# A change to a kernel

A Trainium2 kernel in Tile. Each change is traced through the code before it is run; then its result is given, and at the end why.

## The inputs

The reference program's inputs, by name, type and shape:

~~~text
x: float32 [4, 128, 96, 96]
L0_conv_in_proj_w: float32 [512, 32]
L0_conv_in_proj_b: float32 [512]
L0_conv_dw_w: float32 [256, 1, 5]
L0_conv_ssm_in_w: float32 [32, 256]
L0_conv_ssm_delta_w: float32 [32, 256]
L0_conv_ssm_delta_b: float32 [32]
L0_conv_ssm_b_w: float32 [32, 256]
L0_conv_ssm_b_b: float32 [32]
L0_conv_ssm_c_w: float32 [32, 256]
L0_conv_ssm_c_b: float32 [32]
L0_conv_ssm_d: float32 [32]
L0_conv_ssm_out_w: float32 [256, 32]
L0_conv_mix_w: float32 [256, 64]
L0_conv_mix_b: float32 [256]
L0_conv_out_proj_w: float32 [128, 256]
L0_conv_out_proj_b: float32 [128]
L0_conv_fuse_w: float32 [128, 512]
L0_conv_fuse_b: float32 [128]
~~~

## The kernel

This version passes the check below. Parts that the changes do not touch are left out, as marked.

~~~python
from contextlib import ExitStack
import concourse.bass as bass
import concourse.tile as tile
from concourse import mybir
from concourse._compat import with_exitstack
from concourse.masks import make_identity
F32 = mybir.dt.float32
I32 = mybir.dt.int32
AF = mybir.ActivationFunctionType
ALU = mybir.AluOpType
P = 128
B, DIM, HH, WW = 4, 128, 96, 96
L = HH * WW
HID, MH, K = 256, 32, 5
GN_GROUPS, GN_EPS = 32, 1e-5
DMIN, DMAX = 0.999, 0.9999
MID, HALF = 0.99945, 0.00044998
PAD = K // 2
R = 4
LN = 16
NS = HH // LN
N = LN * WW // R
M = WW // R
LAG = 6
UB = 8
NP = NS * R
TURN = (1, 2, 3, 0)
PLANES = (1, 2, 0, 3)
# ... lines 29 to 38 left out
):
    nc = tc.nc
    wp = ctx.enter_context(tc.tile_pool(name="weights", bufs=1))
    big = ctx.enter_context(tc.tile_pool(name="big", bufs=1))
    sp = ctx.enter_context(tc.tile_pool(name="stats", bufs=2))
    ps = ctx.enter_context(tc.tile_pool(name="psum", bufs=1, space=bass.MemoryType.PSUM))
    dp = ctx.enter_context(tc.tile_pool(name="kept", bufs=1, space=bass.MemoryType.DRAM))
    acc = big.tile([P, R, HH, M], F32, name="acc")
    accf = acc.rearrange("p r h m -> p (r h m)")
    x_in = [big.tile([P, R, N + 1], F32, name=f"x_in{s}") for s in range(2)]
# ... lines 49 to 54 left out
    for ph, (b, order, dirs) in enumerate(phases):
        for st in range(NS):
            for k, p in enumerate(TURN):
                for s in range(2):
                    units.append(
# ... lines 60 to 72 left out
    NU = len(units)
    psum = ps.tile([P, 8, 512], F32, name="psum")
    SSM, TAPS, PROJ = 0, 0, (4, 5)
    FRONT = (7, 6, 2, 3)
    def bank(i):
        return psum[:, i, :]
    def mm(o, col, lhsT, rhs, start, stop):
        r = slice(32 * col, 32 * col + 32)
        return nc.tensor.matmul(o[r, : rhs.shape[-1]], lhsT, rhs, start=start, stop=stop,
                                skip_group_check=True)
    rp = ctx.enter_context(tc.tile_pool(name="shared", bufs=1))
    def shared():
        return rp.tile([P, 6 * (N + 1)], F32, tag="shared", name="shared")
    opening = shared()
    w_out_fuse, id32 = opening[:, : 16 * P], opening[:, 17 * P : 17 * P + 32]
    gmean = wp.tile([P, P], F32, name="gmean")
    gmeans = (gmean, opening[:, 16 * P : 17 * P])
    per = DIM // GN_GROUPS
# ... lines 91 to 103 left out
    gmask = wp.tile([P, 4], F32, name="gmask")
# ... lines 105 to 115 left out
    SC = 384
    NSC = L // SC
    stats, free = {}, [FRONT[1]]
    def stats_of(b):
        if b not in stats:
            stats[b] = sp.tile([P, NSC, 6], F32, tag="bn", bufs=1, name=f"bn_{b}")
        return stats[b]
    def product(o, lhsT, rhs):
        for c in range(4):
            mm(o, c, lhsT[:, 32 * c : 32 * c + 32], rhs, True, True)
    def stats_first(b):
        mv = sp.tile([P, 2], F32, tag="mv", name=f"mv_{b}")
# ... lines 128 to 131 left out
        mean = sp.tile([P, 1], F32, tag="mean", name=f"mean_{b}")
        nc.vector.tensor_copy(mean, pm[:, 0:1])
        dev = sp.tile([P, 1], F32, tag="dev", name=f"dev_{b}")
        nc.vector.tensor_sub(dev, mv[:, 0:1], mean)
        ex = sp.tile([P, 1], F32, tag="ex", name=f"ex_{b}")
        nc.vector.scalar_tensor_tensor(ex, dev, dev, mv[:, 1:2], ALU.mult, ALU.add)
        gm4 = sp.tile([P, 4], F32, tag="gm4", name=f"gm4_{b}")
        nc.vector.tensor_scalar_mul(gm4, gmask, mean)
# ... lines 140 to 143 left out
        var = sp.tile([P, 2], F32, tag="var", name=f"var_{b}")
        nc.vector.tensor_scalar_add(var, pv[:, 0:2], GN_EPS)
        inv = sp.tile([P, 2], F32, tag="inv", name=f"inv_{b}")
        std = sp.tile([P, 2], F32, tag="err", name="std")
# ... lines 148 to 151 left out
        wns = sp.tile([P, 2, P], F32, tag="wn", name=f"wn_{b}")
# ... lines 153 to 155 left out
        bn = sp.tile([P, 8], F32, tag="bnorm", name=f"bnorm_{b}")
# ... lines 157 to 160 left out
        for g in range(4):
            for q in range(R):
                mm(pb[:, 4 + g : 5 + g], q, wn[0:32, 32 * g : 32 * g + 32], mean[0:32, :], True, True)
        nc.vector.tensor_sub(bn, b_in, pb[:, 0:8])
        nc.vector.tensor_scalar_mul(bn[:, 2:4], bn[:, 2:4], 0.5)
    def stats_finish(b):
        mv, mean, dev, ex, gm4, var, inv, err, wns, bn = (
            sp.tile([P] + shape, F32, tag=tag, name=f"{tag}_{b}")
# ... lines 169 to 174 left out
        def newton():
            nc.gpsimd.tensor_mul(err, inv, inv)
            nc.gpsimd.tensor_mul(err, err, var)
            nc.gpsimd.tensor_scalar(err, err, -0.5, 1.5, ALU.mult, ALU.add)
            nc.gpsimd.tensor_mul(inv, inv, err)
        def gather():
            nc.vector.bn_aggr(mv, stats[b].rearrange("p c s -> p (c s)"))
        def means():
            product(pm[:, 0:1], gmean, mv[:, 0:1])
        def spreads():
            nc.vector.tensor_copy(mean, pm[:, 0:1])
            nc.vector.tensor_scalar(dev, mv[:, 0:1], mean, None, ALU.subtract)
            nc.vector.tensor_scalar(ex, dev, dev, mv[:, 1:2], ALU.mult, ALU.add)
            nc.gpsimd.tensor_scalar(gm4, gmask, mean, None, ALU.mult)
        def variances():
            product(pm[:, 0:1], gmean, ex)
        def guess():
            nc.vector.tensor_scalar_add(var, pm[:, 0:1], GN_EPS)
            bits = inv.bitcast(I32)
            nc.vector.tensor_single_scalar(bits, var.bitcast(I32), 1, ALU.logical_shift_right)
            nc.vector.tensor_scalar(bits, bits, -1.0, float(0x5F3759DF), ALU.mult, ALU.add)
        def scale_w():
            nc.vector.tensor_scalar(err, inv, inv, var, ALU.mult, ALU.mult)
            nc.vector.tensor_scalar(err, err, -0.5, 1.5, ALU.mult, ALU.add)
            nc.vector.tensor_scalar(inv, inv, err, None, ALU.mult)
            nc.vector.tensor_scalar_mul(wn, w_in[:, 0, :], inv)
        def roll():
            for e in range(2):
                nc.sync.dma_start(wns[half(e), 1, :], wns[half(1 - e), 0, :])
        def biases():
            product(pm[:, 0:4], wn, gm4)
        def finish():
            nc.vector.tensor_sub(bn[:, 0:4], b_in[:, 0:4], pm[:, 0:4])
            nc.gpsimd.tensor_scalar(bn[:, 2:4], bn[:, 2:4], 0.5, None, ALU.mult)
            stats[b] = (wns, bn)
            roll()
# ... lines 211 to 221 left out
    def half(s):
        return slice(64 * s, 64 * s + 64)
    def fresh(step):
        return step * UB < NU and step % NS < NS // 2
    def load_front(step, s, r, q):
        if fresh(step):
            un = units[step * UB + s]
            nc.sync.dma_start(
                x_in[s][r, q, :], xs[un["b"], un["lay"], r, q, bass.ds(un["st"] * N, N + 1)]
            )
    def gate_at(un):
        return (un["p"] + PAD) % R, (un["p"] + PAD) // R
    def mirror(n):
        if n % NP < NP // 2:
            return None
        st, k = divmod(n % NP, R)
        return (NS - 1 - st) * R + TURN.index(R - 1 - TURN[k])
    def load_gate(i):
        if i < NU and mirror(i // 2) is None:
            un = units[i]
            q, _ = gate_at(un)
            nc.sync.dma_start(
                x_in[un["s"]][half(1 - un["s"]), q, :],
                xs[un["b"], un["lay"], half(1 - un["s"]), q, bass.ds(un["st"] * N, N + 1)],
            )
    def load(src, name, queue=nc.sync):
        t = wp.tile(list(src.shape), F32, tag=name, name=name)
        queue.dma_start(t, src)
        return t
    def load_x(chunks):
        for c, n in chunks:
            nc.sync.dma_start(accf[:, bass.ds(c * SC, n * SC)], xr[b0, :, bass.ds(c * SC, n * SC)])
            for e in range(c, c + n):
                nc.vector.bn_stats(stats_of(b0)[:, e, :], accf[:, bass.ts(e, SC)])
    b0 = phases[0][0]
    mid = wp.tile([P, 1], F32, name="mid")
    nc.gpsimd.memset(mid, MID)
    turned = wp.tile([P, 3], F32, name="turned")
    first_table = turned[:, 0:1]
    nc.gpsimd.memset(first_table, 1.0)
    nc.scalar.activation(first_table, first_table, AF.Sqrt)
# ... lines 263 to 282 left out
    def less_of(p):
        return 1 if p < 2 else 0
    def alone(p):
        return p in (0, R - 1)
    def less_rows(s, p):
        low = 64 * ((less_of(p) + s + 1) % 2)
        return slice(low, low + 64)
    band = wp.tile([P, 2, R, 4, 32], F32, name="band")
    less = wp.tile([P, R // 2, 4, 32], F32, name="less")
    w_fin = wp.tile([P, 4, 2, P], F32, name="w_fin")
    b_fin = wp.tile([P, 1], F32, name="b_fin")
# ... lines 294 to 317 left out
    wk = ctx.enter_context(tc.tile_pool(name="work", bufs=2))
    gates = [wk.tile([P, 2, 2, N], F32, tag=f"gate{e}", bufs=1, name=f"gate{e}") for e in range(2)]
    kept = [
        [dp.tile([P, 2, 2, N], F32, tag=f"kept{e}_{m}", name=f"kept{e}_{m}") for m in range(NP // 2)]
# ... lines 322 to 330 left out
    def chunks_of(t):
        return chunk_plan.get(t, [])
    def load_chunks(t):
        ahead = chunks_of(t - 1) + chunks_of(t) + chunks_of(t + 1)
        for b, c in ahead:
            if (b, c) not in loaded and len(chunks) < 3:
                loaded.add((b, c))
                chunks[b, c] = wk.tile([P, SC], F32, tag="xs", bufs=3, name=f"xs_{b}_{c}")
                nc.sync.dma_start(chunks[b, c], xr[b, :, bass.ts(c, SC)])
    loaded = set()
    def stats_chunks(t):
        for b, c in chunks_of(t):
            if (b, c) not in chunks:
                load_chunks(t)
            nc.vector.bn_stats(stats_of(b)[:, c, :], chunks.pop((b, c)))
    sils = {}
    def new_sil(of):
        return sil_tile(of).rearrange("p j g s n -> p s j g n")
    def sil_tile(of):
        return wk.tile([P, 2, 4, 2, N + 1], F32, tag="sil", name=f"sil_{of}")
    kept_sil = [dp.tile([2, P, 2, 2, N + 1], F32, tag=f"sil{e}", name=f"sil{e}") for e in range(2)]
    kept_front = [dp.tile([R, P, 2, N + 1], F32, tag=f"front{e}", name=f"front{e}") for e in range(2)]
    def front(i, banks, half=False):
        for _ in front_parts(i, banks, half):
            pass
    def front_parts(i, banks, half=False):
        step, g = divmod(i, R)
        if g == 0:
            sils[step] = new_sil(step)
        yield from compute_front(step, g, banks, half)
        after_front(step, g)
        if g == R - 1:
            keep_lone(step)
    SETS = (slice(1, 3), slice(0, R, 3))
    def mirrored(i):
        step, g = divmod(i, R)
        if step * UB >= NU or fresh(step):
            return
        st = step % NS
        if st in (NS // 2, NS // 2 + 1):
            sils[step] = sils[step - 1 - 2 * (st - NS // 2)]
        elif g < 3:
            load_silu(step, g + 1)
    def load_planes(step, h):
        for s in range(2):
            load_front(step, s, half(s), SETS[h])
    def new_front(i, banks):
        step, f = divmod(i, R)
        if f == 0:
            sils[step] = new_sil(step)
            lone[step] = lone_tile(step)
        def one(s, j):
            q = R - 1 - PLANES[f] if s else PLANES[f]
            a = slice(64 * s + 32 * j, 64 * s + 32 * j + 32)
            nc.tensor.matmul(
                bank(banks[2 * j + s])[:, : N + 1], stats[units[step * UB]["b"]][0][a, s, :], x_in[s][a, q, :],
                start=True, stop=True,
            )
        return one
    def new_silu(i, banks, streams=(0, 1)):
        step, f = divmod(i, R)
        bn = stats[units[step * UB]["b"]][1]
        for s in streams:
            q = R - 1 - PLANES[f] if s else PLANES[f]
            nc.scalar.activation(
                sils[step][:, s, 1, q, :], bank(banks[2 + s])[:, : N + 1], AF.Silu, bias=bn[:, 1:2]
            )
    def stage_of(step, f):
        return lone[step][:, (slice(0, 2), slice(2, 4), slice(0, 5, 4), slice(3, 6, 2))[f], :]
    def new_stage(i, banks):
        step, f = divmod(i, R)
        bn, sil, stage, q = stats[units[step * UB]["b"]][1], sils[step], stage_of(step, f), PLANES[f]
        nc.scalar.activation(
            stage, psum[:, banks[0] : banks[0] + 2, : N + 1], AF.Silu, bias=bn[:, 0:1]
        )
        if step % NS == 0:
            nc.scalar.activation(stage[:, q // 2, 0:1], mid, AF.Copy, scale=0.0)
            nc.gpsimd.memset(sil[:, q // 2, 1, min(q, R - 1 - q), 0:1], 0.0)
        for m in range(4):
            nc.sync.dma_start(sil[32 * q : 32 * q + 32, :, 0, m, :], stage[32 * m : 32 * m + 32, :, :])
    def new_rest(i):
        step, f = divmod(i, R)
        st, stage, e = step % NS, stage_of(step, f), step // NS % 2
        if st < NS // 2 - 1 and f % 2:
            load_planes(step + 1, f // 2)
        if st == 0:
            nc.sync.dma_start(kept_front[e][PLANES[f]], stage)
            if f == R - 1 - (e == 0):
                keep_silu(step, 0)
        elif st == 1 and f == 0:
            keep_silu(step - 1, 1)
    def whole_front(i, banks, stage_first=False):
        one = new_front(i, banks)
        for s, j in ((0, 1), (1, 1), (0, 0), (1, 0)):
            one(s, j)
        if stage_first:
            new_stage(i, banks)
        new_silu(i, banks, (1, 0) if stage_first else (0, 1))
        if not stage_first:
            new_stage(i, banks)
        new_rest(i)
    def edges(step, g, j, engine):
        sil = sils[step]
        if j == 0:
            for s in range(2):
                engine.memset(sil[64 * s : 64 * s + 64, s, 0, g, 0:1], 0.0)
        elif g < 2:
            engine.memset(sil[:, :, 1, g, 0:1], 0.0)
    def after_front(step, g):
        if g == R - 1:
            for s in range(2):
                load_front(step + 1, s, slice(64 * s, 64 * s + 32), slice(0, R))
        for s in range(2):
            load_front(step + 1, s, slice(64 * s + 32, 64 * s + 64), slice(g, g + 1))
    def keep_silu(step, h):
        e = step // NS % 2
        nc.sync.dma_start(kept_sil[e][h], planes_of(step, h))
        if step == 0:
            for g in (2 * h, 2 * h + 1):
                nc.sync.dma_start(by_group(kept_front[e], g), quarter(step, g))
    def planes_of(step, h):
        return sils[step][:, :, 1, SETS[h], :].rearrange("p s g n -> p g s n")
    def quarter(step, g):
        return sils[step][32 * g : 32 * g + 32, :, 0].rearrange("c s m n -> c m s n")
    def by_group(t, g):
        return t[g].rearrange("(m c) s n -> c m s n", m=4)
    def load_silu(step, g):
        e = step // NS % 2
        if g == 0:
            sils[step] = new_sil(step)
        if g % 2 == 0:
            nc.sync.dma_start(planes_of(step, g // 2), kept_sil[e][g // 2])
        nc.sync.dma_start(quarter(step, g), by_group(kept_front[e], g))
    def in_proj(step, g, s, j, bk):
        for c in range(4):
            in_proj_tile(step, g, s, j, bk, c)
    def in_proj_tile(step, g, s, j, bk, c):
        wn = stats[units[step * UB]["b"]][0]
        r = slice(64 * s + 32 * j, 64 * s + 32 * j + 32)
        m, q = (c, g) if j else (g, R - 1 - c if s else c)
        mm(bank(bk), c, wn[r, s, 32 * m : 32 * m + 32], x_in[s][r, q, :], True, True)
    def silu(step, g, s, j, bk):
        bn = stats[units[step * UB]["b"]][1]
        nc.scalar.activation(
            sils[step][:, s, j, g, :],
            bank(bk)[:, : N + 1],
            AF.Silu,
            bias=bn[:, 1:2] if j else bn[:, 4 + g : 5 + g],
        )
    def silu_both(step, g, j, b0):
        bn = stats[units[step * UB]["b"]][1]
        nc.scalar.activation(
            sils[step][:, :, j, g, :],
            psum[:, b0 : b0 + 2, : N + 1],
            AF.Silu,
            bias=bn[:, 1:2] if j else bn[:, 4 + g : 5 + g],
        )
    def compute_front(step, g, banks, half=False):
        parts = [(s, j) for s in range(2) for j in range(2)]
        for s, j in parts:
            in_proj(step, g, s, j, banks[2 * s + j])
        yield
        for s, j in parts:
            silu(step, g, s, j, banks[2 * s + j])
            if half and (s, j) == (0, 1):
                yield
    def gate(bi, s, j, to):
        un = units[bi]
        q, off = gate_at(un)
        r = slice(64 * (1 - s) + 32 * j, 64 * (1 - s) + 32 * j + 32)
        nc.tensor.matmul(bank(to)[:, :N], stats[un["b"]][0][r, s, :], x_in[s][r, q, off : off + N],
                         start=True, stop=True)
    def gate_tile(n, s, j, to, c):
        un = units[2 * n + s]
        q, off = gate_at(un)
        r = slice(64 * (1 - s) + 32 * j, 64 * (1 - s) + 32 * j + 32)
        mm(bank(to), c, stats[un["b"]][0][r, s, bass.ts(c, 32)], x_in[s][r, q, off : off + N],
           True, True)
    turning = (6, 0, 2)
    def ssm(bi, s):
        k = bi - NU + 8 + s
        return turning[k % 3] if bi >= NU - 8 else SSM + 2 * s
    def out_of(bi, s, j):
        z = tbs[bi]
        r = slice(64 * j + 32 * s, 64 * j + 32 * s + 32)
        nc.tensor.matmul(bank(ssm(bi, s) + j)[:, :N], w_so[r, bass.ts(j, P)], z[r, :],
                         start=(bi, s) not in seeded, stop=True, skip_group_check=True)
    def out_tile(bi, s, j, c):
        r = slice(64 * j + 32 * s, 64 * j + 32 * s + 32)
        mm(bank(ssm(bi, s) + j), c, w_so[r, bass.ds(j * P + 32 * c, 32)], tbs[bi][r, :], False, True)
    seeded = set()
    def under(bi, s):
        seeded.add((bi, s))
        nc.scalar.copy(psum[:, ssm(bi, s) : ssm(bi, s) + 2, :N], us[bi][:, s])
    def tanh_one(n, to, s, j, bk):
        bn = stats[units[2 * n]["b"]][1]
        nc.scalar.activation(
            to[:, s, j, :], bank(bk)[:, :N], AF.Tanh, bias=bn[:, 2 + j : 3 + j], scale=0.5
        )
    def tanh_into(n, to, j, source):
        bn = stats[units[2 * n]["b"]][1]
        nc.scalar.activation(to, source, AF.Tanh, bias=bn[:, 2 + j : 3 + j], scale=0.5)
    def keep(n):
        return kept[n // NP % 2][n % NP]
    old_gates = {}
    def tile_of(n):
        return gates[n % 2]
    def load_kept(n):
        m = mirror(n)
        if n % NP < 2 and 1 < n < NU // 2:
            nc.sync.dma_start(tile_of(n), kept[n // NP % 2][n % NP])
        if n < NU // 2 - R and m is not None:
            nc.sync.dma_start(tile_of(n), kept[n // NP % 2][m])
    def load_last(t):
        n = NU // 2 - R
        if t == n:
            lasts.append(sil_tile("last").rearrange("p j (e s) i n -> p (j e) s i n", s=2))
        for e in ((0, 1), (), (2,), (3,))[t - n]:
            old_gates[n + e] = lasts[0][:, e, :, :, :N]
            nc.sync.dma_start(old_gates[n + e], kept[n // NP % 2][mirror(n + e)])
    lasts = []
    def gating(bi, s):
        v = units[bi + s]["v"] = us[bi][:, s]
        m = mirror(bi // 2)
        if m is None:
            g = tile_of(bi // 2)[:, s]
        else:
            g = old_gates.get(bi // 2, tile_of(bi // 2))[:, 1 - s, :, ::-1]
        pz = psum[:, ssm(bi, s) : ssm(bi, s) + 2, :N]
        if (bi, s) not in seeded:
            nc.vector.tensor_add(pz, pz, v)
        nc.vector.scalar_tensor_tensor(v, g, 1.0, pz, ALU.add, ALU.mult)
    us = {}
    def columns(step, sil, k):
        if fresh(step):
            return sil[..., k : k + N]
        return sil[..., 1 - k : 1 - k + N][..., ::-1]
    def blocks(step):
        return [sils[step][:, s if fresh(step) else 1 - s, 0] for s in range(2)]
    def conv(i, banks, alone=False, streams=(0, 1)):
        step, p = units[i]["step"], units[i]["p"]
        sil, k, b0 = blocks(step), less_of(p), min(banks)
        for s in streams:
            for g in range(4):
                mm(bank(b0 + s), g, band[:, s, p, g, :], columns(step, sil[s][:, g, :], 1 - k),
                   True, alone)
    def rich(un):
        step, st, p = un["step"], un["st"], un["p"]
        if step in (0, 1, 4) or st == NS - 1:
            return False
        return p == (2 if fresh(step) else 1)
    edge_sil = [
        [dp.tile([2, P, 2, N + 1], F32, tag=f"edge{e}_{st}", name=f"edge{e}_{st}") for st in range(NS // 2)]
        for e in range(2)
    ]
    lone = {}
    def edge_of(step):
        st = step % NS
        st = st if fresh(step) else NS - 1 - st
        e = step // NS % 2
        return edge_sil[e][st] if st or step < NS else kept_front[e][0::3]
    def keep_lone(step):
        for e, r in enumerate((slice(0, 32), slice(96, P))):
            for s in range(2):
                nc.sync.dma_start(
                    edge_of(step)[e][:, s, :].rearrange("(g c) n -> c g n", g=4), sils[step][r, s, 0, :, :]
                )
    def lone_tile(step):
        if step % NS in (0, 2) and step > 1:
            t = shared()
        else:
            t = wk.tile([P, 6 * (N + 1)], F32, tag="lone", bufs=1, name=f"lone_{step}")
        return t.rearrange("p (a n) -> p a n", n=N + 1)
    def load_lone(step):
        lone[step] = lone_tile(step)
        for e in range(2):
            nc.sync.dma_start(stage_of(step, 2 + e), edge_of(step)[e])
    def add_lone(i, banks):
        step, p = units[i]["step"], units[i]["p"]
        k = less_of(p) if alone(p) else 1 - less_of(p)
        if fresh(step):
            slots = {0: slice(0, None, 5), 2: slice(2, 0, -1), 3: slice(3, 5)}[p]
        else:
            slots = {0: slice(4, 2, -1), 1: slice(1, 3), 3: slice(5, None, -5)}[p]
        slots = lone[step][:, slots]
        nc.vector.scalar_tensor_tensor(
            us[i][:, :, 0, :],
            columns(step, slots, k),
            w_edge[:, 1 - k : 2 - k],
            psum[:, banks[0] : banks[0] + 2, :N],
            ALU.mult,
            ALU.add,
        )
    def conv_less(i, banks, copy=True):
        step, p = units[i]["step"], units[i]["p"]
        sil, k, b0 = blocks(step), less_of(p), min(banks)
        for g in range(4):
            for s in range(2):
                r = less_rows(s, p)
                mm(bank(b0 + s), g, less[r, p - 1, g, :], columns(step, sil[s][r, g, :], k),
                   False, True)
        if copy:
            copy_u(i, banks)
    def conv_half(i, banks, turn):
        step, p = units[i]["step"], units[i]["p"]
        sil, k, b0 = blocks(step), less_of(p), min(banks)
        for g in range(4):
            for s in range(2):
                r = less_rows(1 - s if turn else s, p)
                w = band[r, s, p, g, :] if turn else less[r, p - 1, g, :]
                at = columns(step, sil[s][r, g, :], 1 - k if turn else k)
                mm(bank(b0 + s), g, w, at, not turn, bool(turn))
    def copy_u(i, banks):
        b0 = min(banks)
        if banks == PROJ:
            for s in range(2):
                nc.scalar.copy(us[i][:, s, 0, :], bank(b0 + s)[:, :N])
        else:
            nc.scalar.copy(us[i][:, :, 0, :], psum[:, b0 : b0 + 2, :N])
    def less_both(i, banks):
        step, p = units[i]["step"], units[i]["p"]
        sil, k = blocks(step), less_of(p)
        for g in range(4):
            for s in range(2):
                r = less_rows(s, p)
                mm(bank(banks[s]), g, less[r, p - 1, g, :], columns(step, sil[s][r, g, :], k), False, True)
    def new_u(i):
        us[i] = wk.tile([P, 2, 2, N], F32, tag="u", bufs=LAG + 2, name=f"u_{units[i]['id']}")
    def taps(i, ks, first=None):
        un = units[i]
        step = un["step"]
        sil = sils[step][:, :, 1] if fresh(step) else sils[step][:, ::-1, 1, ::-1]
        part = psum[:, TAPS : TAPS + 2, :N]
        for k in ks:
            off, q = divmod(un["p"] + k, R)
            src = columns(step, sil[:, :, q, :], off)
            if k == 0 and first:
                first.tensor_scalar_mul(part, src, w_tap[:, 0:1])
            elif k == 0:
                nc.scalar.activation(part, src, AF.Copy, scale=w_tap[:, 0:1])
            else:
                nc.vector.scalar_tensor_tensor(
                    us[i][:, :, 1, :] if k == K - 1 else part,
                    src,
                    w_tap[:, k : k + 1],
                    part,
                    ALU.mult,
                    ALU.add,
                )
    scans, tbs, tms = {}, {}, {}
    qb, qc, qa, qs = (slice(MH * i, MH * (i + 1)) for i in range(4))
    def proj(i, banks, apart=False, between=None):
        step, p = units[i]["step"], units[i]["p"]
        if step not in scans:
            t0 = wk.tile([P, N, R], F32, tag="t0", name=f"t0_{step}")
            scans[step] = t0.rearrange("p n r -> p r n")
        ta = scans[step]
        tb = tbs[i] = wk.tile([P, N], F32, tag="t1", bufs=LAG, name=f"t1_{units[i]['id']}")
        turns = [(e, j) for j in ((1, 0) if i else (0, 1)) for e in range(2)]
        apart = apart or not i
        for e, j in sorted(turns) if apart and i else turns:
            if i == 0 and (e, j) == (0, 0):
                first = front_parts(R, (5, 4, 2, 3), half=True)
                next(first)
                next(first)
                first_tap(2)
                for _ in first:
                    pass
            for c, cols in enumerate(((qb, qb, qa, qa), (qs, qs, qc, qc))[e]):
                first, end = (j == 0, j == 1) if apart else (j == 1, j == 0)
                mm(bank(banks[e]), c, w_proj[:, j, cols], us[i][:, c % 2, j, :], first, end)
        pa, pb = (bank(bk)[:, :N] for bk in banks)
        tm = tms[i] = wk.tile([P, N], F32, tag="tm", bufs=1, name=f"tm_{units[i]['id']}")
        nc.scalar.activation(tm, pa, AF.Tanh, bias=b_proj[:, 0:1])
        if between:
            between()
        nc.scalar.copy(tb[0:64, :], pb[0:64, :])
        by_scalar = i == NU - 2
        if by_scalar:
            nc.scalar.activation(
                ta[64:P, p, :], tm[64:P, :], AF.Identity, bias=mid[64:P, :], scale=HALF
            )
        nc.scalar.activation(tb[64:P, :], pb[64:P, :], AF.Tanh, bias=b_proj[64:P, 1:2])
        if not by_scalar:
            nc.gpsimd.tensor_scalar(*decay(i))
        nc.gpsimd.tensor_mul(ta[0:64, p, :], tb[0:64, :], tm[0:64, :])
    def decay(i):
        a = scans[units[i]["step"]][64:P, units[i]["p"], :]
        return (a, tms[i][64:P, :], HALF, MID, ALU.mult, ALU.add)
    def scale_s(i):
        s = tbs[i][0:64, :]
        nc.scalar.activation(s, s, AF.Copy, scale=d_sb[0:64, 0:1])
    def first_tap(i):
        if i < NU:
            taps(i, range(1))
    def scan(step, part, cut=N // 2):
        ta = scans[step]
        seq = ta.rearrange("p r n -> p (n r)")
        r = slice(R * cut, R * N) if part else slice(0, R * cut)
        if part:
            init = ta[64:P, R - 1, cut - 1 : cut]
        elif units[step * UB]["st"] == 0:
# ... lines 733 to 735 left out
        nc.vector.tensor_tensor_scan(
            seq[64:P, r], seq[64:P, r], seq[0:64, r], init, ALU.mult, ALU.add
        )
    def outputs(i, copy=nc.gpsimd.tensor_copy, engine=nc.gpsimd, r=slice(0, N)):
        ta, tb, p = scans[units[i]["step"]], tbs[i], units[i]["p"]
        engine.tensor_mul(ta[0:64, p, r], tb[64:P, r], ta[64:P, p, r])
        engine.tensor_add(tb[0:64, r], ta[0:64, p, r], tb[0:64, r])
        if copy:
            copy(tb[64:P, :], tb[0:64, :])
    done, reload = [], []
    def planes(t, at):
        r, lines = at
        return t.rearrange("p (r h m) -> p r h m", r=R, m=M)[:, r, lines, :]
    def send():
        for b, at in done:
            nc.sync.dma_start(planes(out[b], at), planes(accf, at))
            if b + 1 < B:
                reload.append((b + 1, at))
        done.clear()
    def with_bias(bu):
        return bu["order"] == "H" and bu["st"] >= NS // 2
    def accumulate(bu, bk, adder=nc.gpsimd, last=False):
        b, s, p, st = bu["b"], bu["s"], bu["p"], bu["st"]
        py = bank(bk)
        direct, biased = last and (s == 1 or bu["order"] == "H"), with_bias(bu)
        for j in range(2):
            for c in range(4):
                mm(py, c, w_fin[:, bu["dir"], j, 32 * c : 32 * c + 32], bu["v"][:, j, :],
                   j == 0, j == 1)
        y = py[:, :N]
        if not direct:
            ys = wk.tile([P, N], F32, tag="ys", bufs=4, name=f"ys_{bu['id']}")
            if biased:
                nc.scalar.activation(ys, y, AF.Identity, bias=b_fin)
            else:
                nc.scalar.copy(ys, y)
            y = ys
        if s == 1:
# ... lines 774 to 779 left out
        else:
            part = acc[:, p, bass.ts(st, LN), :]
            y = y.rearrange("p (h m) -> p h m", m=M)
        def add():
            if direct and biased:
                adder.scalar_tensor_tensor(part, y, b_fin, part, ALU.add, ALU.add)
            else:
                adder.tensor_add(part, y, part)
            k = TURN.index(bu["p"])
            if bu["order"] == "H" and bu["st"] >= NS // 2:
                lines = bass.ts(st, LN)
                if b + 1 == B and bu["st"] == NS - 1 and k > 1:
                    done.append((b, (slice(p, p + 1), lines)))
                elif k == 1:
                    done.append((b, (slice(1, 3), lines)))
                elif k == 3:
                    done.append((b, (slice(0, R, 3), lines)))
        return add
    later = {}
    def piece(t, place):
        later.pop((t % NP, place), lambda: None)()
    waiting, held = [], []
    def recurrence(t):
        i, k = 2 * t, t % R
        if k < 2 and 0 <= t // R - 1 < NU // UB:
            cut = N // 2
            for e in range(2):
                if rich(units[2 * (t - k + e)]):
                    cut = N * (3 if e else 1) // 4
            scan(t // R - 1, k, cut)
        if 0 <= i - 10 < NU:
            outputs(i - 10)
    def head_banks(t):
        return PROJ if t % 2 or t >= LAG else FRONT[1::-1]
    early = [None]
    def pair(t):
        i = 2 * t
        banks = head_banks(t)
        if t == R:
            load_lone(1)
        if t:
            new_u(i)
            taps(i, range(1, K))
            single = alone(units[i]["p"])
            conv(i, banks, single)
            if single:
                add_lone(i, banks)
            else:
                conv_less(i, banks, False)
                if t < R:
                    for s in range(2):
                        nc.vector.tensor_copy(us[i][:, s, 0, :], bank(min(banks) + s)[:, :N])
                else:
                    nc.scalar.copy(us[i][:, :, 0, :], psum[:, min(banks) : min(banks) + 2, :N])
            first_tap(i + 2)
            spots = FRONT if banks == PROJ else (5, 4, 2, 3)
            if t < R:
                front(t + R, spots)
            if t >= R:
                whole_front(t + R, (4, 5, 2, 3) if banks != PROJ else (6, 7, 2, 3))
        recurrence(t)
        stats_chunks(t)
        load_chunks(t + 2)
        proj(i, banks)
        n, s = divmod(t, 2)
        if n < 2:
            for j in range(2):
                gate(2 * n, s, j, 2 + j)
            for j in range(2):
                tanh_one(n, tile_of(n), s, j, 2 + j)
            load_gate(2 * n + s + UB)
        if t < 2:
            keep_silu(0, t)
        if t > 3:
            nc.sync.dma_start(keep(t - 4), tile_of(t - 4))
        if t > 0:
            s = tbs[i - 2][0:64, :]
            nc.gpsimd.tensor_scalar(s, s, d_sb[0:64, 0:1], None, ALU.mult)
    def pair_on(t):
        i, k, n, end = 2 * t, t % R, t - LAG, NU // 2
        bi, last = 2 * n, t == end - 1
        late = n > 1 and (n - 1) % (NP * 2) == 0
        un = units[i]
        single, trio = alone(un["p"]), rich(un)
        step, g = divmod(t + R, R)
        ahead, gated = t + R + 1, None
        if ahead * 2 >= NU or not fresh(ahead // R):
            ahead = None
        if mirror(n + 1) is None and (n + 1) % NP > 1:
            gated = n + 1
            to = tile_of(gated)
        elif t % NP in (17, 18) and t + LAG + 1 < end:
            gated = t + LAG + 1
            shift = t % NP - 17
            if shift == 0:
                early[0] = shared()[:, : 5 * N].rearrange("p (e n) -> p e n", n=N)
            to = early[0]
        banks, w = (6, 7), PROJ
        adder = (nc.vector, True) if last else ()
        mirrored(t + R)
        if k == 0 and un["st"] in (NS // 2, NS // 2 + 1):
            lone[un["step"]] = lone[un["step"] - 1 - 2 * (un["st"] - NS // 2)]
        elif k == 0 and un["st"] == NS - 1:
            load_lone(un["step"])
        def add_next(bk):
            return accumulate(waiting.pop(0), bk, *adder) if n else None
        def settle(add, wait=False):
            if add:
                held.append(add) if late or wait else add()
        ahead_of = not single and not trio and not last
        first = add_next(2) if ahead_of else None
        if trio:
            conv_half(i, banks, 0)
            nc.scalar.copy(turned[:, 0:2], psum[:, banks[0] : banks[0] + 2, 0])
        if n:
            under(bi, 1)
        if trio:
            first = add_next(w[0])
        if k in (1, 3) or late:
            for b, at in reload:
                nc.sync.dma_start(planes(accf, at), planes(xr[b], at))
            reload.clear()
        if t < end - 2:
            send()
        new_u(i)
        taps(i, range(1, K))
        split = single and n and not last
        if trio:
            conv_half(i, banks, 1)
        else:
            conv(i, banks, single, (0,) if split else (0, 1))
        if split:
            first = add_next(w[0])
            conv(i, banks, single, (1,))
        if not n:
            whole_front(t + R, (4, 5, 2, 3), True)
        if single or trio:
            add_lone(i, banks)
        if k == 0 and rich(units[i + 2]):
            nc.gpsimd.tensor_copy(turned[:, 2:3], us[i][:, 1, 1, 0:1])
        recurrence(t)
        piece(t, 0)
        stats_chunks(t)
        if t + 2 < end:
            load_chunks(t + 2)
        for add in held:
            add()
        held.clear()
        settle(first if ahead_of or split or trio else add_next(w[0]))
        if not (single or trio):
            conv_less(i, banks, False)
        if n:
            under(bi, 0)
        if not (single or trio):
            copy_u(i, banks)
        settle(add_next(w[1]), k == R - 1 and not last)
        spots = (6, 7, 4, 5)
        if ahead is not None:
            one = new_front(ahead, spots)
        def gate_of(s, j, bk):
            if gated is not None:
                gate(2 * gated, s, j, bk)
            elif ahead is not None:
                one(1 - s, j)
        gate_of(1, 1, 4)
        out_of(bi, 1, 1)
        out_of(bi, 0, 0)
        out_of(bi, 0, 1)
        out_of(bi, 1, 0)
        gate_of(1, 0, 7)
        gate_of(0, 0, 6)
        gate_of(0, 1, 5)
        piece(t, 1)
        for s in range(2):
            gating(bi, s)
            if s == 0 and gated is not None:
                for x, y in ((1, 4), (0, 5)):
                    if gated % NP > 1:
                        tanh_one(gated, to, x, 1, y)
                    else:
                        spot = to[:, (1 - x - shift) % 5]
                        tanh_into(gated, spot, 1, bank(y)[:, :N])
                        nc.sync.dma_start(keep(gated)[:, x, 1], spot)
            elif s == 0 and ahead is not None:
                new_silu(ahead, spots)
        piece(t, 2)
        first_tap(i + 2)
        if gated is not None:
            if gated % NP > 1:
                both = to[:, :, 0]
            else:
                spot = 2 - shift
                both = to[:, spot : spot + 2]
            tanh_into(gated, both, 0, psum[:, 6:8, :N])
        if un["order"] == "V" and un["b"] + 1 < B and un["st"] == NS - 1 and k == R - 1:
            later.update(stats_finish(un["b"] + 1))
        if gated is not None:
            for s in range(2):
                load_gate(2 * gated + s + UB)
        for m in {14: (10,), 15: (10,), 19: (7, 8)}.get(t % NP, ()):
            for s in range(2):
                load_gate(2 * (t + m) + s)
        if gated is not None:
            if gated % NP > 1:
                nc.sync.dma_start(keep(gated), to)
            else:
                nc.sync.dma_start(keep(gated)[:, :, 0], both)
        if ahead is not None:
            new_stage(ahead, spots)
        load_kept(n + 2)
        if ahead is not None:
            new_rest(ahead)
        if t % NP in (9, 10) and un["step"] // NS < 2 * B - 1:
            load_planes((un["step"] // NS + 1) * NS, t % NP - 9)
        if last:
            for s in range(2):
                under(bi + 2, s)
            outputs(i - 8, None)
        proj(i, PROJ, True)
        if last:
            for add in held:
                add()
            held.clear()
        scale_s(i - 2)
        waiting.extend(units[bi : bi + 2])
        if t >= end - 4:
            load_last(t)
# ... lines 1007 to 1010 left out
    def tail():
        first, end = NU // 2 - LAG, NU // 2
        wait = []
        def ssm_out(n):
            for s in range(2):
                for j in range(2):
                    out_of(2 * n, s, j)
        def z_copy(n):
            nc.scalar.copy(tbs[2 * n][64:P, :], tbs[2 * n][0:64, :])
        def gate_units(n):
            for s in range(2):
                gating(2 * n, s)
                under(2 * n + 2, s)
        def product(n, s, bk):
            if s == 0:
                accumulate(units[2 * n], bk)()
            else:
                wait.append(accumulate(units[2 * n + 1], bk, nc.vector, True))
        def add():
            wait.pop(0)()
            send()
# ... lines 1032 to 1035 left out
        scale_s(NU - 2)
        for part in range(2):
            scan(NU // UB - 1, part)
            outputs(2 * first + 4, None, r=bass.ts(part, N // 2))
        ssm_out(first + 1)
        outputs(2 * first + 8, None)
        for held_add in adds:
            held_add()
        gate_units(first + 1)
        outputs(2 * first + 6, None, nc.vector)
        outputs(2 * first + 10, None)
        product(first, 0, 4)
        product(first, 1, 5)
        z_copy(first + 2)
        product(first + 1, 0, 4)
        add()
        ssm_out(first + 2)
        for n in range(first + 2, end - 1):
            gate_units(n)
            z_copy(n + 1)
            product(n - 1, 1, 5)
            add()
            product(n, 0, 4)
            ssm_out(n + 1)
        send()
        last = 2 * (end - 1)
        half = N // 2
        for s in range(2):
            bu = units[last + s]
            v = us[last][:, s]
            g = old_gates[last // 2][:, 1 - s, :, ::-1]
            for e in range(2):
                r = bass.ts(e, half)
                pz = psum[:, ssm(last, s) : ssm(last, s) + 2, r]
                nc.vector.scalar_tensor_tensor(v[:, :, r], g[:, :, r], 1.0, pz, ALU.add, ALU.mult)
        spots = iter((5, 4, 2, 3, 7, 6))
        for i, s, e in ((-2, 1, 0), (-1, 0, 0), (-1, 0, 1), (-2, 1, 1), (-1, 1, 0), (-1, 1, 1)):
            i += NU // 2
            bu = units[2 * i + s]
            r = bass.ts(e, half)
            py = bank(next(spots))
            for j in range(2):
                for c in range(4):
                    mm(py, c, w_fin[:, bu["dir"], j, 32 * c : 32 * c + 32], us[2 * i][:, s, j, r],
                       j == 0, j == 1)
            y = py[:, :half]
            lines = bu["st"] * LN + e * LN // 2
            if s:
                lines = HH - lines - LN // 2
                y = y[:, ::-1]
            r = R - 1 - bu["p"] if s else bu["p"]
            part = acc[:, r, bass.ds(lines, LN // 2), :]
            y = y.rearrange("p (h m) -> p h m", m=M)
            if not with_bias(bu):
                nc.vector.tensor_add(part, y, part)
            else:
                nc.vector.scalar_tensor_tensor(part, y, b_fin, part, ALU.add, ALU.add)
            if s and bu["end"]:
                at = slice(r, r + 1), bass.ds(lines, LN // 2)
            elif e:
                at = slice(r, r + 1), bass.ts(NS - 1 - bu["st"] if s else bu["st"], LN)
            else:
                continue
            nc.sync.dma_start(planes(out[bu["b"]], at), planes(accf, at))
    def start():
        def filler(n):
            nc.tensor.matmul(
                bank(7)[:, :n], accf[:, bass.ds(10 * SC, P)], accf[:, bass.ds(10 * SC, n)],
                start=True, stop=True,
            )
        def outer(d, i, copy):
            for j in range(2):
                nc.tensor.matmul(
                    bank(i)[:, bass.ts(j, P)], w_out[:, bass.ts(j, P)], w_fuse[:, d, :],
                    start=True, stop=True,
                )
            copy(w_of[:, d].rearrange("p j c -> p (j c)"), bank(i)[:, : 2 * P])
        def inner(ds, i):
            for n, (d, j) in enumerate((d, j) for d in ds for j in range(2)):
                nc.tensor.matmul(
                    bank(i)[:, bass.ts(n, P)], w_mix[:, j, :], w_of[:, d, j, :],
                    start=n == 0, stop=True, skip_group_check=True,
                )
            to = w_fin[:, ds[0] : ds[-1] + 1].rearrange("p d j c -> p (d j c)")
            nc.vector.tensor_scalar_mul(to, bank(i), 0.5)
        last_stats = stats_of(b0)
        pieces = stats_first(b0)
        for n in (512, 512, 512):
            filler(n)
        next(pieces)
        for c, n in ((NSC - 5, 192), (NSC - 4, 192), (NSC - 3, 192), (NSC - 2, 192), (NSC - 1, 256)):
            nc.tensor.matmul(
                bank(7)[:, :6], accf[:, bass.ds(10 * SC, P)], last_stats[:, c, :], start=True, stop=True
            )
            filler(n)
        next(pieces)
        outer(0, 0, nc.scalar.copy)
        outer(1, 1, nc.scalar.copy)
        next(pieces)
        outer(2, 4, nc.scalar.copy)
        next(pieces)
        outer(3, 5, nc.vector.tensor_copy)
        filler(128)
        for _ in pieces:
            pass
        sils[0] = new_sil(0)
        banks = ((2, 3), (6, 7), (0, 1), (4, 5)), ((2, 3), (6, 7), (4, 5), (2, 3))
        def burst(j, g):
            for s in range(2):
                in_proj(0, g, s, j, banks[j][TURN.index(g) if j else g][s])
        def silus(j, g):
            for s in range(2):
                silu(0, g, s, j, banks[j][TURN.index(g) if j else g][s])
            edges(0, g, j, nc.vector)
        def load_rows(j, r):
            for s in range(2):
                load_front(1, s, slice(64 * s + 32 * j, 64 * s + 32 * j + 32), r)
        for g in range(R):
            burst(0, g)
        silus(0, 0)
        burst(1, TURN[0])
        silus(0, 1)
        burst(1, TURN[1])
        silus(0, 2)
        inner((0, 1), 0)
        inner((2, 3), 1)
        for w in (w_of, w_fuse):
            for e in (2, 1):
                nc.gpsimd.tensor_add(w[:, 0:e], w[:, 0:e], w[:, e : 2 * e])
        load_rows(0, slice(0, R))
        load_rows(1, slice(TURN[0], TURN[0] + 1))
        silus(0, 3)
        new_u(0)
        burst(1, TURN[2])
        silus(1, TURN[0])
        taps(0, (0,), nc.vector)
        burst(1, TURN[3])
        load_rows(1, slice(TURN[1], R))
        load_rows(1, slice(0, TURN[0]))
        silus(1, TURN[1])
        taps(0, (1,))
        conv(0, head_banks(0))
        silus(1, TURN[2])
        taps(0, (2,))
        silus(1, TURN[3])
        conv_less(0, head_banks(0))
        taps(0, (3, 4))
        keep_lone(0)
        load_lone(0)
        pf = bank(3)
        terms = [(w_of[:, 0, j, :], b_mix[:, j : j + 1]) for j in range(2)] + [(w_fuse[:, 0, :], b_out)]
        for i, (lhsT, rhs) in enumerate(terms):
            nc.tensor.matmul(pf[:, 0:1], lhsT, rhs, start=(i == 0), stop=(i == len(terms) - 1))
        nc.scalar.activation(b_fin, pf[:, 0:1], AF.Identity, bias=b_fuse)
    with tc.manual_schedule(
        engines={
            nc.tensor.engine, nc.vector.engine, nc.scalar.engine, nc.gpsimd.engine, nc.sync.engine
        }
    ):
        start()
        for t in range(LAG):
            pair(t)
        for t in range(LAG, NU // 2):
            pair_on(t)
        tail()
_NAMES = ["xr", "xs", "small", "fuse", "main"]
def kernel(**inputs):
    import numpy as np
    import concourse.bacc as bacc
    from concourse.bass_utils import run_bass_kernel_spmd
    v = {k.removeprefix("L0_conv_"): np.asarray(a) for k, a in inputs.items()}
    x = v["x"]
    def halves(wT):
        return wT.reshape(2, P, -1).transpose(1, 0, 2)
    seq_h = x.reshape(B, DIM, L)
    seq_v = x.transpose(0, 1, 3, 2).reshape(B, DIM, L)
    seqs = np.stack([seq_v, seq_v[:, :, ::-1], seq_h, seq_h[:, :, ::-1]], axis=1)
    seqs[:, 1::2] = np.roll(seqs[:, 1::2], 64, axis=2)
    seqs = np.pad(seqs, ((0, 0), (0, 0), (0, 0), (PAD, PAD)))
    dw = np.pad(v["dw_w"].reshape(HID, K)[:P].reshape(4, 32, K), ((0, 0), (0, 0), (R - 1, R)))
    bb, cb, db = v["ssm_b_b"], v["ssm_c_b"], v["ssm_delta_b"]
    mix = np.zeros((P, 2, P), np.float32)
    for g in range(4):
        r = slice((g % 2) * 64, (g % 2) * 64 + 64)
        mix[r, g // 2, r] = v["mix_w"][g * 64 : (g + 1) * 64, :]
    w_in = v["in_proj_w"].reshape(4, P, 32).transpose(0, 2, 1).reshape(P, P)
    small = [
        np.stack([dw[..., q : q + 8] for q in range(R)])
        .transpose(0, 2, 1, 3)[[[0, 3], [1, 2], [2, 1], [3, 0]]]
        .transpose(0, 2, 1, 3, 4),
        v["in_proj_b"].reshape(4, P).T,
        np.tile(v["in_proj_b"][:P].reshape(4, 32).T, (R, 1)),
        v["dw_w"].reshape(HID, K)[P:],
        np.concatenate([bb, bb, db, db]),
        np.concatenate([cb, cb, cb, cb]),
        np.tile(v["ssm_d"], 4),
        v["mix_b"].reshape(2, P).T,
        v["out_proj_b"],
        v["fuse_b"],
        v["dw_w"].reshape(HID, K)[:P, [K - 1, 0]],
    ]
    fuse = [v["out_proj_w"], v["fuse_w"].reshape(DIM, 4, DIM).transpose(2, 1, 0), mix]
    main = [
        w_in,
        np.roll(w_in, 64, axis=0),
        halves(
            np.concatenate(
                [v["ssm_b_w"], v["ssm_c_w"], v["ssm_delta_w"], v["ssm_in_w"]], axis=0
            ).T
        ),
        np.tile(v["ssm_out_w"].T, (4, 1)),
    ]
    laid = {
        "xr": x.reshape(B, DIM, HH, M, R).transpose(0, 1, 4, 2, 3).reshape(B, DIM, L),
        "xs": seqs.reshape(B, 4, DIM, L // R + 1, R).transpose(0, 1, 2, 4, 3),
    }
# ... lines 1252 to 1257 left out
    for name in _NAMES:
        a = np.ascontiguousarray(laid[name])
        arrays[f"in_{name}"] = a
        args.append(
            nc.dram_tensor(
                f"in_{name}", a.shape, mybir.dt.from_np(a.dtype), kind="ExternalInput"
            ).ap()
        )
    res = nc.dram_tensor("out_0", (B, DIM, L), F32, kind="ExternalOutput").ap()
# ... lines 1267 to 1272 left out
~~~

## The check

Each version is built for the chip and then run in the instruction-level simulator with its race detector on. The run must end, and the outputs must be finite and agree with the reference within bounds. A version can fail by a data race, a semaphore race, a deadlock, NaN or inf, wrong values, a read of memory that it has not written, or a refusal by the build. The simulator fills memory that was never written with NaN and refuses most reads of bytes that still belong to an earlier tile. Tile gives a tile its slot at its first write; tiles of one tag take their slots in the order in which the code first writes them, while other ready work may be reordered; a deadlock over slots is found when the kernel is built.

## Change 1, to the kernel above

~~~diff
--- before.py
+++ after.py
@@ -631,6 +631,13 @@
                    False, True)
         if copy:
             copy_u(i, banks)
+    halves_of = [None, None]
+    def behind(later, sooner):
+        tc.add_manual_dep(
+            later.ins, sooner.ins.name,
+            mybir.DependencyInfo(mybir.DependencyClass.Sync, mybir.DependencyReason.DATA),
+            reason="row tiles of one bank",
+        )
     def conv_half(i, banks, turn):
         step, p = units[i]["step"], units[i]["p"]
         sil, k, b0 = blocks(step), less_of(p), min(banks)
@@ -639,7 +646,11 @@
                 r = less_rows(1 - s if turn else s, p)
                 w = band[r, s, p, g, :] if turn else less[r, p - 1, g, :]
                 at = columns(step, sil[s][r, g, :], 1 - k if turn else k)
-                mm(bank(b0 + s), g, w, at, not turn, bool(turn))
+                done_at = mm(bank(b0 + s), g, w, at, not turn, bool(turn))
+                if turn and g == 0:
+                    behind(done_at, halves_of[s])
+                if not turn:
+                    halves_of[s] = done_at
     def copy_u(i, banks):
         b0 = min(banks)
         if banks == PROJ:
@@ -890,7 +901,7 @@
         first = add_next(2) if ahead_of else None
         if trio:
             conv_half(i, banks, 0)
-            nc.scalar.copy(turned[:, 0:2], psum[:, banks[0] : banks[0] + 2, 0])
+            conv_half(i, banks, 1)
         if n:
             under(bi, 1)
         if trio:
@@ -904,9 +915,7 @@
         new_u(i)
         taps(i, range(1, K))
         split = single and n and not last
-        if trio:
-            conv_half(i, banks, 1)
-        else:
+        if not trio:
             conv(i, banks, single, (0,) if split else (0, 1))
         if split:
             first = add_next(w[0])
~~~

### Trace

1. The hunks, in order.
 - Hunk 1 adds a two-entry list `halves_of` and a helper `behind(later, sooner)`. The helper calls `tc.add_manual_dep` with class `Sync`, and no memory is involved.
 - Hunk 2 keeps the return value of `mm` in `conv_half`. In turn 0 it stores that value in `halves_of[s]`; in turn 1 at `g == 0` it adds an edge. The banks are `b0 + s`, i.e. 6 and 7 from `pair_on`.
 - Hunk 3 removes the ScalarE copy of column 0 of banks 6 and 7 into `turned[:, 0:2]` and puts `conv_half(i, banks, 1)` in its place.
 - Hunk 4 removes the later `conv_half(i, banks, 1)` and turns the `else` into `if not trio`.

2. What the removed copy did. `nc.scalar.copy(turned[:, 0:2], psum[:, banks[0] : banks[0] + 2, 0])` read both banks between the two halves. It had to wait for the turn 0 matmuls, and the turn 1 matmuls had to wait for it. That was an indirect PE → ACT → PE order. Does any printed line use the value? `turned[:, 0:1]` is `first_table`, used at the start, and `turned[:, 2:3]` is written separately by GpSimd. No printed line reads `turned[:, 0:2]` after the removed copy, so no stale value is consumed in what is visible.

3. Which row tiles meet in which bank? Take a fresh step with p = 2, so `less_of(2)` = 0.
 - `less_rows(0, 2)`: low = 64 * (1 % 2) = 64. `less_rows(1, 2)`: low = 64 * (2 % 2) = 0.
 - Turn 0: bank 6 gets rows 64..127, bank 7 gets rows 0..63.
 - Turn 1 uses `less_rows(1 - s, p)`: bank 6 gets rows 0..63, bank 7 gets rows 64..127.
 
 For a mirrored step p = 1, `less_of` = 1, and the halves are exchanged with the same pattern. Each bank is therefore written by two different row tiles. The Trainium skill's PSUM page states that two TensorE writes from different row tiles into one bank × quadrant can collide, and that software must separate them. In-order issue alone is not taken as enough here.

4. Does the new edge cover every pair? The order within a turn is g = 0..3 outside and s = 0, 1 inside.
 - After turn 0, `halves_of[0]` is the g = 3, s = 0 matmul (seventh of eight), and `halves_of[1]` is g = 3, s = 1 (eighth).
 - Turn 1, first matmul (g = 0, s = 0, bank 6): `behind(done_at, halves_of[0])`. Second (g = 0, s = 1, bank 7): behind `halves_of[1]`.
 - The middle ones, g = 1 and g = 2, and the last, g = 3, carry no edge of their own. They follow the waiting matmuls in the PE queue, and the TensorE page gives matmuls program order for start and for completion. A wait on the last turn 0 matmul of a bank thus covers the four of that bank.
 - While the first turn 1 matmul runs on bank 6, the eighth turn 0 matmul may still run on bank 7. These are different banks, so they do not collide.

5. Is the direction of the edge right? The call form is `add_manual_dep(from_inst, to_inst.name, ...)`, and `issue_after(ins)` describes an edge "to `ins`" from each later instruction. So the first argument is the dependent. `later.ins, sooner.ins.name` matches, and the edge points backwards in program order. No cycle arises: turn 1 waits on PE work already issued, which needs nothing from turn 1.

6. Does the edge become an actual wait although both ends are on TensorE? The class is `Sync`, not `NoSync`. Waits are emitted where the required tick is ahead of the tick the engine has observed. The automatic tracking gives two TensorE instructions queue order only. Whether a manual `Sync` edge within TensorE might be reduced to queue order is not settled by the printed code. If it were, the two row tiles would be unordered in banks 6 and 7. This stays open as the main risk, with the requested class favouring a real wait.

7. Flags after the move. Turn 0 passes `start = not turn` = True, and turn 1 passes start False, stop True. `mm` puts column tile g on partitions 32g..32g+31. Turn 0's start clears the written-bits of quadrant g in the bank and sets them over N columns. N = 16 * 96 / 4 = 384, which fits one 512-column bank. Turn 1 accumulates on exactly those columns. Previously `under(bi, 1)` and `add_next(w[0])` lay between the halves; these touch the SSM banks and bank 4, never 6 or 7 for a normal t. At the end of the kernel `ssm` can return 6 for bi ≥ NU − 8. Does a trio occur there? NU = 4 * 2 * 24 * 2 = 384 if there are eight phases of six stages, eight units each. bi ≥ 376 with bi = i − 12 means i ≥ 388, outside `pair_on`. However `last` calls `under(bi + 2, s)`, and the last pair has st = NS − 1, which `rich` excludes. No overlap results.

8. Correction of the count in step 7: LAG = 6, so bi = 2(t − 6) = i − 12 holds, and the largest i is NU − 2, so bi reaches NU − 14 only; `last` reaches NU − 12. The conclusion about `ssm` stands without relying on the value of NU.

9. Operands of the moved turn 1. It reads `band[r, s, p, g, :]` and `columns(step, sil[s][r, g, :], 1 - k)`. `band` is written once before. `sils[step]` is that of the current step; the fronts and `mirrored(t + R)` fill the next step's tile, and the tag `sil` has two slots. The other operands were readable for turn 0 at the same point, and turn 1 reads the other 64 rows of the same tile. Those rows are filled by DMAs or activations issued earlier in program order, and their dependencies are tracked. Nothing between the old and new place (`under`, `add_next(w[0])`, reload, `send`, `new_u`, `taps`) writes them.

10. Readers after it. `add_lone(i, banks)` still runs for a trio, after `new_u(i)` has created `us[i]`. It reads banks 6 and 7 on VectorE and waits for the turn 1 matmuls by tracking. The next writes to 6 and 7 are the gate or front matmuls, ordered behind that read. `conv_less` stays excluded for a trio.

11. The rewritten branch. `split = single and n and not last`, and `single` requires p in (0, 3), while `rich` requires p 1 or 2. With trio true, `if not trio` skips `conv`, and split is false. With trio false, the old else body runs unchanged.

12. Names. `mm` has `return nc.tensor.matmul(...)`, so `done_at` is the instruction handle. `halves_of` is altered by index, so closure scoping is fine. Turn 0 always precedes turn 1 for a trio, so `None` never reaches `behind`. `mybir` is imported and `tc` is the argument. The left-out parts of `accumulate`, `scan`, `tail` and others do not decide any of this.

13. Weighing. The data flow, flags, banks and operands survive the move, and no build-time name problem or cycle shows. The riskiest new access is turn 1's first write into bank 6 from the other row tile, closed by `behind(done_at, halves_of[s])` with class `Sync`. The one remaining way to fail is that this edge yields no wait, which would show as a race between row tiles. The forecast is a pass, with that reservation.

Verdict before the run: it passes the check (chance of passing: 66 in 100).

### Result

The version failed with a data race.

~~~text
PsumBankConflict: PSUM bank conflict (core 0): PE WRITE(psum_72) and the earlier PE WRITE(psum_72) both use PSUM bank 6, partitions 0-31, and nothing orders them: the earlier instruction is PE instruction #526 and engine PE is only synchronized with PE instructions through #509. PSUM collision: two Tensor Engine matmuls from different row tiles (stationary operands at SBUF partitions 64 and 0, tiling mode 64x32) write the same PSUM bank quadrant (partitions 0-31 and 0-31) without ordering. The PE array runs different row tiles of one tiling mode concurrently; on trn2 this is NRT error 1004 (PSUM_COLLISION) at 4 or more fp32 columns per matmul and silently wrong sums at 1-2 columns.
Prior Instruction I-1091 :  PE Matmult wait:S[Activation_49]>=112 out=[dt.float32@psum_72_set+3072:[[4096, 32], [1, 384]]] in=[dt.float32@sil_2_735_set+394240:[[6160, 64], [1, 384]], dt.float32@less_143_set+16512:[[256, 64], [1, 32]]] start_tensor_calc=True stop_tensor_calc=False tile_size=(64, 32) tile_position=(64, 0) 
Current Instruction I-1099 :  PE Matmult out=[dt.float32@psum_72_set+3072:[[4096, 32], [1, 384]]] in=[dt.float32@sil_2_735_set+1:[[6160, 64], [1, 384]], dt.float32@band_142_set+256:[[1024, 64], [1, 32]]] start_tensor_calc=False stop_tensor_calc=True tile_size=(64, 32) tile_position=(0, 0) 
~~~

## Why change 1 failed

Another version passed the same check. Against the failing version (the hunks that bear on the fault; 2 others are left out):

~~~diff
--- before.py
+++ after.py
@@ -631,13 +631,6 @@
                    False, True)
         if copy:
             copy_u(i, banks)
-    halves_of = [None, None]
-    def behind(later, sooner):
-        tc.add_manual_dep(
-            later.ins, sooner.ins.name,
-            mybir.DependencyInfo(mybir.DependencyClass.Sync, mybir.DependencyReason.DATA),
-            reason="row tiles of one bank",
-        )
     def conv_half(i, banks, turn):
         step, p = units[i]["step"], units[i]["p"]
         sil, k, b0 = blocks(step), less_of(p), min(banks)
@@ -646,11 +639,7 @@
                 r = less_rows(1 - s if turn else s, p)
                 w = band[r, s, p, g, :] if turn else less[r, p - 1, g, :]
                 at = columns(step, sil[s][r, g, :], 1 - k if turn else k)
-                done_at = mm(bank(b0 + s), g, w, at, not turn, bool(turn))
-                if turn and g == 0:
-                    behind(done_at, halves_of[s])
-                if not turn:
-                    halves_of[s] = done_at
+                mm(bank(b0 + s), g, w, at, not turn, bool(turn))
     def copy_u(i, banks):
         b0 = min(banks)
         if banks == PROJ:
@@ -901,7 +890,7 @@
         first = add_next(2) if ahead_of else None
         if trio:
             conv_half(i, banks, 0)
-            conv_half(i, banks, 1)
+            nc.scalar.copy(turned[:, 0:2], psum[:, banks[0] : banks[0] + 2, 0])
         if n:
             under(bi, 1)
         if trio:
@@ -915,13 +904,17 @@
         new_u(i)
         taps(i, range(1, K))
         split = single and n and not last
-        if not trio:
+        if trio:
+            conv_half(i, banks, 1)
+        else:
             conv(i, banks, single, (0,) if split else (0, 1))
         if split:
             first = add_next(w[0])
             conv(i, banks, single, (1,))
         if not n:
             whole_front(t + R, (4, 5, 2, 3), True)
+            seeded.add((bi, 0))
+            nc.vector.tensor_copy(psum[:, SSM : SSM + 2, :N], us[bi][:, 0])
         if single or trio:
             add_lone(i, banks)
         if k == 0 and rich(units[i + 2]):
~~~

In a trio, `conv_half(i, banks, 0)` is now followed at once by `conv_half(i, banks, 1)`. The message shows the first matmul of each call. I-1091 uses `less` from partition 64, and I-1099, eight ids later, uses `band` from partition 0. Both write bank 6 (offset 3072 = 6 * 512), partitions 0-31.

I-1099 prints no wait. The checker counts PE as synchronized with itself only through #509, while I-1091 is #526. So the `Sync` edge from `behind(done_at, halves_of[s])` put no wait on I-1099. Likely the builder took queue order as enough for two PE instructions; how it drops the edge is not printed.

The repair restores `nc.scalar.copy(turned[:, 0:2], psum[:, banks[0] : banks[0] + 2, 0])` and the later turn 1. ScalarE reads column 0 of banks 6 and 7 on all partitions after the turn 0 matmuls, and turn 1 writes those bytes after that read. This real PE → ScalarE → PE chain is a cure; removing `behind` loses nothing that worked.

The deciding rule is in the PSUM skill page and the message: different row tiles of one tiling mode must not write one bank × quadrant unordered. The page measured error 1004 at 4 or more columns; here there are 384, so a chip would be harmed (this kernel: not run on one).

The trace in hindsight. Step 6 went wrong. It asked whether a manual `Sync` edge "might be reduced to queue order", left that open, and let "the requested class" favour a wait. Step 13 then called the access "closed by `behind(done_at, halves_of[s])`", which no step had established. Step 4's cover argument is correct only if the wait exists.

Steps 2 and 3 already held the case: the removed copy was the PE → ACT → PE order, and both banks receive two row tiles. After hunk 3 no other engine's access to banks 6 and 7 stands between the turns, so only an edge with PE at both ends remained. Automatic tracking gives such a pair queue order alone, and waits are emitted only where a required tick is ahead of the observed one; nothing printed showed that a manual edge escapes this. An unproven sole guard should have pulled the forecast to a race.

The bank, column and unit counts in steps 3, 4, 7 and 8 hold.

To carry over. When a change replaces a PSUM read by another engine with a manual dependency between two TensorE matmuls of different row tiles of one tiling mode in one bank and quadrant, check that a real semaphore wait results. In this case the `Sync` edge within PE left the second matmul without one.
